# A change to a kernel

A Trainium2 kernel in raw Bass. Each change is traced through the code before it is run; then its result is given, and at the end why.

## The inputs

From the reference program:

~~~python
kernel_name = 'mk_vit_tower_postln_d1_tok_img256_r4_887709'
~~~

The reference program's inputs, by name, type and shape:

~~~text
x: float32 [4, 64, 128, 64]
L0_tok_W: float32 [64, 1152]
L0_attn_Wq: float32 [64, 64]
L0_attn_bq: float32 [64]
L0_attn_Wk: float32 [64, 64]
L0_attn_bk: float32 [64]
L0_attn_Wv: float32 [64, 64]
L0_attn_bv: float32 [64]
L0_ffn_Wq_pk: float32 [64, 512]
L0_ffn_pk_keys: float32 [2, 64, 8, 32]
L0_ffn_Wq: float32 [64, 512]
L0_ffn_keys_table: float32 [32768, 64]
L0_ffn_values_table: float32 [32768, 64]
L0_ffn_Wo: float32 [512, 64]
~~~

## The kernel

This version passes the check below.

~~~python
from contextlib import ExitStack
import concourse.bass as bass
from concourse import mybir
F32, F16, U32 = mybir.dt.float32, mybir.dt.float16, mybir.dt.uint32
ALU = mybir.AluOpType
ACT = mybir.ActivationFunctionType
AX_X = mybir.AxisListType.X
B, C, T, V = 4, 64, 128, 64
PATCH, STRIDE = 16, 8
N = T // STRIDE
S = V * N
P = 128
TPB = S // P
TILES = B * TPB
VT = P // N
D = 64
FREQS = PATCH // 2 + 1
H, NK, TOPK, DK = 8, 64, 16, 32
NKV = NK * NK
KV = 2 * D
SCALE = D ** -0.5
EPS = 1e-5
NEWTON = 3
NORM_STEPS = 4 + 3 * NEWTON
FRONT_STEPS = 3 + NORM_STEPS
ROUTE_STEPS = 17
NEG = -1e30
LOW = -3e38
SLOTS = 4
GROUP = 4
BLOCKS = [(0, 1, 16), (1, 1, 8), (2, 2, 5), (4, 4, 3), (8, 8, 1)]
CAND = sum(nr * nc_ for _, nr, nc_ in BLOCKS)
PLACES = -(-CAND // 8) * 8
MID = NKV // 2
def build(nc, x, w_tok, w_qkv, w_pk, keys, w_q, table, w_o, dft, ident_d, mask_d, iota_d, hbase_d, out):
    with ExitStack() as ctx:
        def sb(name, shape, dt=F32):
            return ctx.enter_context(nc.sbuf_tensor(name, shape, dt))
        def ps(name, shape):
            return ctx.enter_context(nc.psum_tensor(name, shape, F32))
        def sem(name):
            return ctx.enter_context(nc.semaphore(name))
        ident = sb("ident", [P, P])
        mask = sb("mask", [P, S - P + S])
        iota = sb("iota", [P, PLACES, TOPK], F16)
        hbase = sb("hbase", [P, H, TOPK])
        dftm = sb("dftm", [4 * FREQS, STRIDE])
        weff = sb("weff", [P, STRIDE, D])
        wqkv = sb("wqkv", [D + 1, 3, D])
        wpk = sb("wpk", [DK, 2 * H, D])
        keysT = sb("keysT", [DK, 2 * H, NK])
        msim = sb("msim", [D, 2 * H * NK])
        wffq = sb("wffq", [D, H * D])
        wo = sb("wo", [P, 4, D])
        k1T = sb("k1T", [D, S])
        v1 = sb("v1", [P, TPB, D])
        kT = sb("kT", [D, H, S])
        vs = sb("vs", [P, TPB, H, D])
        xin = sb("xin", [P, T * VT])
        hT = sb("hT", [D + 1, P])
        hn = sb("hn", [P, D])
        q1T = sb("q1T", [D, P])
        mask1 = sb("mask1", [P, S])
        mask2 = sb("mask2", [P, S])
        sm = sb("sm", [P, S])
        prob = sb("prob", [P, S])
        pT = sb("pT", [P, S])
        col = sb("col", [P, 16])
        y1 = sb("y1", [P, D])
        x1 = sb("x1", [P, D])
        x1c = sb("x1c", [P, D])
        x1T = sb("x1T", [D, P])
        sims = sb("sims", [P, 2, H, NK])
        rest = sb("rest", [P, 2, GROUP, NK])
        rs = sb("rs", [P, 2, GROUP, TOPK])
        ri = sb("ri", [P, 2, GROUP, TOPK], U32)
        code1 = sb("code1", [P, GROUP, TOPK])
        cs = sb("cs", [P, GROUP, CAND])
        cs2 = sb("cs2", [P, GROUP, CAND])
        cc = sb("cc", [P, GROUP, CAND])
        fs = sb("fs", [P, GROUP, TOPK])
        fd = sb("fd", [P, GROUP, TOPK])
        fe = sb("fe", [P, GROUP, TOPK])
        pos = sb("pos", [P, GROUP, TOPK], U32)
        posh = sb("posh", [P, GROUP, TOPK], F16)
        eq = sb("eq", [P, GROUP, PLACES, TOPK], F16)
        ccm = sb("ccm", [P, GROUP, PLACES, TOPK], F16)
        picked = sb("picked", [P, GROUP, TOPK])
        fsum = sb("fsum", [P, 2, GROUP])
        idx = sb("idx", [P, H, TOPK], U32)
        wgt = sb("wgt", [P, H, TOPK])
        G = sb("G", [P, SLOTS, TOPK, KV])
        wtok = G[0:4 * FREQS].rearrange("p s k (h c) -> p (s k) (h c)", c=C)
        kvn = sb("kvn", [P, KV])
        qT = sb("qT", [D, H, P])
        on = sb("on", [P, H * D])
        oT = sb("oT", [P, 4, P])
        col2 = [sb(f"col2_{i}", [P, 4]) for i in range(2)]
        colb = sb("colb", [P, 16])
        y2 = sb("y2", [P, D])
        yo = sb("yo", [P, D])
        psS = ps("psS", [P, S])
        psT = ps("psT", [P, S])
        psA = ps("psA", [P, 512])
        psK = ps("psK", [P, 512])
        psO = ps("psO", [P, 512])
        psF = ps("psF", [D, P])
        c_loaded = sem("c_loaded")
        zeroed = sem("zeroed")
        wtok_zeroed = sem("wtok_zeroed")
        prep_pe = sem("prep_pe")
        prep_act = sem("prep_act")
        x_loaded = sem("x_loaded")
        tok_done = sem("tok_done")
        hT_ready = sem("hT_ready")
        proj_done = sem("proj_done")
        qkv_ready = sem("qkv_ready")
        mask1_ready = sem("mask1_ready")
        mask2_ready = sem("mask2_ready")
        s1_done = sem("s1_done")
        s1_masked = sem("s1_masked")
        p1_ready = sem("p1_ready")
        p1T_done = sem("p1T_done")
        p1T_ready = sem("p1T_ready")
        pv1_done = sem("pv1_done")
        x1_ready = sem("x1_ready")
        x1T_done = sem("x1T_done")
        x1T_ready = sem("x1T_ready")
        sims_done = sem("sims_done")
        sims_ready = sem("sims_ready")
        fd_ready = sem("fd_ready")
        fe_ready = sem("fe_ready")
        routed = sem("routed")
        gathered = [sem(f"gathered{i}") for i in range(SLOTS)]
        weighted = sem("weighted")
        combined = sem("combined")
        kv_summed = sem("kv_summed")
        v_ready = sem("v_ready")
        kT_done = sem("kT_done")
        kT_ready = sem("kT_ready")
        qT_done = sem("qT_done")
        qT_ready = sem("qT_ready")
        s2_done = sem("s2_done")
        s2_masked = sem("s2_masked")
        p2_ready = sem("p2_ready")
        p2T_done = sem("p2T_done")
        p2T_ready = sem("p2T_ready")
        pv2_done = sem("pv2_done")
        o_ready = sem("o_ready")
        oT_done = sem("oT_done")
        oT_ready = sem("oT_ready")
        wo_done = sem("wo_done")
        y_ready = sem("y_ready")
        stored = sem("stored")
        yo_free = sem("yo_free")
        cc_ready = sem("cc_ready")
        ccm_ready = sem("ccm_ready")
        front_step = sem("front_step")
        route_step = sem("route_step")
        mix_step = sem("mix_step")
        scores_step = sem("scores_step")
        own_waits = sem("own_waits")
        back_step = sem("back_step")
        consts = [
            (ident[:], ident_d), (mask[:], mask_d), (iota[:].rearrange("p c k -> p (c k)"), iota_d),
            (hbase[:].rearrange("p h k -> p (h k)"), hbase_d), (dftm[:], dft),
            (wqkv[:], w_qkv), (wpk[:], w_pk), (keysT[:], keys), (wffq[:], w_q),
            (wo[:], w_o.rearrange("(c p) o -> p c o", p=P)),
        ]
        w_rows = w_tok.rearrange("o (r c) -> r o c", c=C)
        n_rows = 2 * FREQS
        block = ctx.enter_context(nc.Block())
        def tile_in_batch(t):
            return t % TPB
        def own(engine):
            engine.sem_inc(own_waits, 1)
        @block.sync
        def _(sp):
            def load_x(t):
                src = x[bass.ds(t, 1)].rearrange("o c s v -> (o c) s v")
                view = xin[:].rearrange("p (s v) -> p s v", v=VT)
                sp.dma_start(view[0:C], src).then_inc(x_loaded, 16)
                sp.dma_start(view[C:P, 0:T - STRIDE], src[:, STRIDE:T]).then_inc(x_loaded, 16)
                sp.dma_start(view[C:P, T - STRIDE:T],
                             src[:, T - 1:T].broadcast_to([C, STRIDE, VT])).then_inc(x_loaded, 16)
            load_x(0)
            sp.sem_inc(yo_free, 1)
            sp.wait_ge(wtok_zeroed, 1)
            sp.dma_start(wtok[0:n_rows, :, 0:C], w_rows).then_inc(c_loaded, 16)
            sp.dma_start(wtok[n_rows:2 * n_rows, :, C:P], w_rows).then_inc(c_loaded, 16)
            for dst, src in consts:
                sp.dma_start(dst, src).then_inc(c_loaded, 16)
            sp.wait_ge(tok_done, 1)
            load_x(1)
            def store(t):
                sp.wait_ge(y_ready, t + 1)
                own(sp)
                sp.dma_start(out[bass.ds(t, 1)].rearrange("o p d -> (o p) d"), yo[:]).then_inc(stored, 16)
                sp.wait_ge(stored, 16 * t + 16)
                sp.sem_inc(yo_free, 1)
            with sp.Fori(0, TILES - 2) as t:
                sp.wait_ge(tok_done, t + 2)
                own(sp)
                load_x(t + 2)
                store(t)
            store(TILES - 2)
            store(TILES - 1)
        @block.gpsimd
        def _(pool):
            nc.gpsimd.memset(vs[:], 0.0)
            nc.gpsimd.memset(kT[:], 0.0).then_inc(zeroed, 1)
            def gathers(t, first):
                for h in range(H):
                    if h % GROUP == 0:
                        pool.wait_ge(routed, 2 * t + h // GROUP + 1)
                    if not (first and h < SLOTS):
                        pool.wait_ge(combined, H * t + h - SLOTS + 1)
                    own(pool)
                    for k in range(TOPK):
                        pool.indirect_dma_start(
                            G[:, h % SLOTS, k, :], None, table,
                            bass.IndirectOffsetOnAxis(idx[:, h, k:k + 1], 0),
                        ).then_inc(gathered[h % SLOTS], 16)
            gathers(0, True)
            with pool.Fori(1, TILES) as t:
                gathers(t, False)
        @block.tensor
        def _(pe):
            def scores_T(done):
                for j in range(TPB):
                    last = pe.transpose(psT[:, j * P:(j + 1) * P], prob[:, j * P:(j + 1) * P], ident[:])
                last.then_inc(done, 1)
            pe.wait_ge(c_loaded, 16 * (2 + len(consts)))
            for o in range(D):
                pe.matmul(psS[:, o * STRIDE:(o + 1) * STRIDE], wtok[:, o, :], dftm[:], start=True, stop=True)
            for i in range(2 * H):
                last = pe.matmul(psT[0:D, i * NK:(i + 1) * NK], wpk[:, i, :], keysT[:, i, :], start=True, stop=True)
            last.then_inc(prep_pe, 1)
            pe.wait_ge(prep_act, 1)
            def front_tokens(t):
                pe.wait_ge(x_loaded, 48 * t + 48)
                xv = xin[:].rearrange("p (n s v) -> p s v n", s=STRIDE, v=VT)
                for s in range(STRIDE):
                    last = pe.matmul(psA[0:D, 0:P], weff[:, s, :], xv[:, s], start=(s == 0), stop=(s == STRIDE - 1))
                last.then_inc(tok_done, 1)
                pe.wait_ge(hT_ready, t + 1)
                pe.matmul(psA[0:D, 128:256], wqkv[:, 0, :], hT[:], start=True, stop=True)
                pe.matmul(psA[0:D, 256:384], wqkv[:, 1, :], hT[:], start=True, stop=True)
                pe.matmul(psA[:, 384:448], hT[:], wqkv[:, 2, :], start=True, stop=True)
                pe.transpose(psA[:, 448:512], hT[0:D, :], ident[0:D, 0:D]).then_inc(proj_done, 1)
            def front_attention(t):
                pe.wait_ge(qkv_ready, t + 1)
                for j in range(2):
                    last = pe.matmul(psS[:, j * 512:(j + 1) * 512], q1T[:], k1T[:, j * 512:(j + 1) * 512],
                                     start=True, stop=True)
                last.then_inc(s1_done, 1)
                pe.wait_ge(p1_ready, t + 1)
                scores_T(p1T_done)
                pe.wait_ge(p1T_ready, t + 1)
                for j in range(TPB):
                    last = pe.matmul(psA[:, 0:D], pT[:, j * P:(j + 1) * P], v1[:, j, :],
                                     start=(j == 0), stop=(j == TPB - 1))
                last.then_inc(pv1_done, 1)
            def front_scores(t):
                pe.wait_ge(x1_ready, t + 1)
                own(pe)
                pe.transpose(psA[0:D, 128:256], x1[:], ident[:]).then_inc(x1T_done, 1)
                pe.wait_ge(x1T_ready, t + 1)
                for j in range(2):
                    last = pe.matmul(psS[:, j * 512:(j + 1) * 512], x1T[:], msim[:, j * 512:(j + 1) * 512],
                                     start=True, stop=True)
                last.then_inc(sims_done, 1)
                pe.wait_ge(sims_ready, t + 1)
            def queries(t):
                for h in range(H):
                    last = pe.matmul(psT[0:D, h * P:(h + 1) * P], wffq[:, h * D:(h + 1) * D], x1T[:],
                                     start=True, stop=True)
                last.then_inc(qT_done, 1)
                pe.wait_ge(qT_ready, t + 1)
            def slot(new, old, first_tile=False):
                if old:
                    t, h = old
                    pe.wait_ge(kT_ready, H * t + h + 1)
                    for j in range(2):
                        last = pe.matmul(psS[:, j * 512:(j + 1) * 512], qT[:, h, :], kT[:, h, j * 512:(j + 1) * 512],
                                         start=True, stop=True)
                    last.then_inc(s2_done, 1)
                if new:
                    t, h = new
                    pe.wait_ge(weighted, H * t + h + 1)
                    rows = G[:, h % SLOTS].rearrange("p k d -> p (k d)")
                    for k in range(4):
                        last = pe.matmul(psK[:], ident[:], rows[:, k * 512:(k + 1) * 512], start=(k == 0), stop=(k == 3))
                    last.then_inc(combined, 1)
                if old:
                    t, h = old
                    pe.wait_ge(p2_ready, H * t + h + 1)
                    scores_T(p2T_done)
                if new:
                    t, h = new
                    pe.wait_ge(kv_summed, H * t + h + 1)
                    own(pe)
                    pe.transpose(psF[:], kvn[:, 0:D], ident[:]).then_inc(kT_done, 1)
                if old:
                    t, h = old
                    pe.wait_ge(p2T_ready, H * t + h + 1)
                    pe.wait_ge(v_ready, H * t + h + 1)
                    if not (first_tile and h == 0):
                        pe.wait_ge(o_ready, H * t + h)
                    for j in range(TPB):
                        last = pe.matmul(psO[:, h % 2 * D:(h % 2 + 1) * D], pT[:, j * P:(j + 1) * P], vs[:, j, h, :],
                                         start=(j == 0), stop=(j == TPB - 1))
                    last.then_inc(pv2_done, 1)
            def back(t):
                pe.wait_ge(o_ready, H * t + H)
                for c in range(4):
                    last = pe.transpose(psT[:, c * P:(c + 1) * P], on[:, c * P:(c + 1) * P], ident[:])
                last.then_inc(oT_done, 1)
                pe.wait_ge(oT_ready, t + 1)
                for c in range(4):
                    last = pe.matmul(psO[:, 2 * D:3 * D], oT[:, c, :], wo[:, c, :], start=(c == 0), stop=(c == 3))
                last.then_inc(wo_done, 1)
            def tile(t, first_tile=False, last_tile=False):
                for h in range(H):
                    slot((t, h), (t, h - 1) if h else None if first_tile else (t - 1, H - 1), first_tile)
                    if h == 0:
                        queries(t)
                    if h == 1 and not first_tile:
                        back(t - 1)
                    if not last_tile:
                        if h == 1:
                            front_tokens(t + 1)
                        if h == 2:
                            front_attention(t + 1)
                        if h == 3:
                            front_scores(t + 1)
            front_tokens(0)
            front_attention(0)
            front_scores(0)
            tile(0, first_tile=True)
            with pe.Fori(1, TILES - 1) as t:
                tile(t)
            tile(TILES - 1, last_tile=True)
            slot(None, (TILES - 1, H - 1))
            back(TILES - 1)
        @block.scalar
        def _(act):
            act.wait_ge(prep_pe, 1)
            nc.scalar.copy(weff[:].rearrange("p s o -> p o s"), psS[:, 0:512].rearrange("p (o s) -> p o s", s=STRIDE))
            nc.scalar.copy(msim[:], psT[0:D, :])
            act.wait_ge(zeroed, 4)
            nc.scalar.copy(hn[:], ident[:, 0:D]).then_inc(prep_act, 1)
            def mask_for(t, dst, ready):
                at = (TPB - 1) * P - tile_in_batch(t) * P
                nc.scalar.copy(dst[:], mask[:, bass.ds(at, S)]).then_inc(ready, 1)
            def front_tokens(t):
                j = tile_in_batch(t)
                mask_for(t, mask1, mask1_ready)
                act.wait_ge(tok_done, t + 1)
                nc.scalar.copy(hT[0:D, :], psA[0:D, 0:P]).then_inc(hT_ready, 1)
                act.wait_ge(proj_done, t + 1)
                nc.scalar.mul(q1T[:], psA[0:D, 128:256], SCALE)
                nc.scalar.copy(k1T[:, bass.ds(j * P, P)], psA[0:D, 256:384])
                nc.scalar.copy(v1[:, bass.ds(j, 1), :].rearrange("p o d -> p (o d)"), psA[:, 384:448])
                nc.scalar.copy(hn[:], psA[:, 448:512]).then_inc(qkv_ready, 1)
            def front_attention(t):
                act.wait_ge(s1_masked, t + 1)
                nc.scalar.activation(prob[:], sm[:], ACT.Exp, bias=col[:, 1:2], accum_out=col[:, 2:3]).then_inc(p1_ready, 1)
                act.wait_ge(p1T_done, t + 1)
                nc.scalar.copy(pT[:], psT[:]).then_inc(p1T_ready, 1)
            def front_scores(t):
                act.wait_ge(x1T_done, t + 1)
                nc.scalar.copy(x1T[:], psA[0:D, 128:256]).then_inc(x1T_ready, 1)
                act.wait_ge(sims_done, t + 1)
                nc.scalar.copy(sims[:].rearrange("p a h k -> p (a h k)"), psS[:]).then_inc(sims_ready, 1)
            def route(t, r):
                act.wait_ge(cc_ready, 2 * t + r + 1)
                nc.scalar.copy(ccm[:, :, 0:CAND, :], cc[:, :, :, None].broadcast_to([P, GROUP, CAND, TOPK])).then_inc(ccm_ready, 1)
                act.wait_ge(fd_ready, 2 * t + r + 1)
                nc.scalar.activation(fe[:], fd[:], ACT.Exp).then_inc(fe_ready, 1)
            def queries(t):
                mask_for(t, mask2, mask2_ready)
                act.wait_ge(qT_done, t + 1)
                nc.scalar.mul(qT[:].rearrange("p h q -> p (h q)"), psT[0:D, :], SCALE).then_inc(qT_ready, 1)
            def slot(new, old):
                if old:
                    t, h = old
                    c = col2[h % 2]
                    act.wait_ge(s2_masked, H * t + h + 1)
                    nc.scalar.activation(prob[:], sm[:], ACT.Exp, bias=c[:, 1:2], accum_out=c[:, 2:3]).then_inc(p2_ready, 1)
                if new:
                    t, h = new
                    act.wait_ge(kv_summed, H * t + h + 1)
                    nc.scalar.copy(vs[:, bass.ds(tile_in_batch(t), 1), h, :].rearrange("p o d -> p (o d)"),
                                   kvn[:, D:KV]).then_inc(v_ready, 1)
                if old:
                    t, h = old
                    act.wait_ge(p2T_done, H * t + h + 1)
                    nc.scalar.copy(pT[:], psT[:]).then_inc(p2T_ready, 1)
                if new:
                    t, h = new
                    act.wait_ge(kT_done, H * t + h + 1)
                    nc.scalar.copy(kT[:, h, bass.ds(tile_in_batch(t) * P, P)], psF[:]).then_inc(kT_ready, 1)
            def back(t):
                act.wait_ge(oT_done, t + 1)
                nc.scalar.copy(oT[:].rearrange("p c q -> p (c q)"), psT[:, 0:512]).then_inc(oT_ready, 1)
            def tile(t, first_tile=False, last_tile=False):
                for h in range(H):
                    slot((t, h), (t, h - 1) if h else None if first_tile else (t - 1, H - 1))
                    if h == 0:
                        queries(t)
                    if h == 1 and not first_tile:
                        back(t - 1)
                    if not last_tile:
                        if h == 1:
                            front_tokens(t + 1)
                        if h == 2:
                            front_attention(t + 1)
                        if h == 3:
                            front_scores(t + 1)
                        if h == 4 or h == 6:
                            route(t + 1, (h - 4) // 2)
            front_tokens(0)
            front_attention(0)
            front_scores(0)
            route(0, 0)
            route(0, 1)
            tile(0, first_tile=True)
            with act.Fori(1, TILES - 1) as t:
                tile(t)
            tile(TILES - 1, last_tile=True)
            slot(None, (TILES - 1, H - 1))
            back(TILES - 1)
        @block.vector
        def _(dve):
            def steps(s, per_call, call, first=0, last=None):
                k = [first]
                def link(ins):
                    k[0] += 1
                    assert k[0] <= per_call
                    ins.then_inc(s, 1)
                    dve.wait_ge(s, per_call * call + k[0])
                    return ins
                def closed():
                    assert k[0] == (per_call if last is None else last), k
                return link, closed
            nc.vector.memset(wtok, 0.0).then_inc(wtok_zeroed, 1)
            nc.vector.memset(k1T[:], 0.0).then_inc(zeroed, 1)
            nc.vector.memset(v1[:], 0.0).then_inc(zeroed, 1)
            nc.vector.memset(hT[D:D + 1, :], 1.0)
            nc.vector.memset(ccm[:], 0.0).then_inc(zeroed, 1)
            def norm(link, y, c, dst):
                link(nc.vector.bn_stats(c[:, 4:10], y[:]))
                own(dve)
                link(nc.vector.bn_aggr(c[:, 10:12], c[:, 4:10]))
                v, y0, t = c[:, 13:14], c[:, 12:13], c[:, 14:15]
                link(nc.vector.tensor_scalar(v, c[:, 11:12], EPS, None, ALU.add))
                link(nc.vector.tensor_scalar(y0.bitcast(U32), v.bitcast(U32), -0.5, float(0x5F3759DF), ALU.mult, ALU.add))
                for _ in range(NEWTON):
                    link(nc.vector.scalar_tensor_tensor(out=t, in0=v, scalar=y0, in1=y0, op0=ALU.mult, op1=ALU.mult))
                    link(nc.vector.tensor_scalar(t, t, -0.5, 1.5, ALU.mult, ALU.add))
                    link(nc.vector.tensor_scalar(y0, y0, t, None, ALU.mult))
                return nc.vector.tensor_scalar(dst[:], y[:], c[:, 10:11], c[:, 12:13], ALU.subtract, ALU.mult)
            def masked_max(link, m, c):
                own(dve)
                link(nc.vector.tensor_tensor_reduce(out=sm[:], in0=psS[:], in1=m[:], scale=1.0, scalar=LOW,
                                                    op0=ALU.add, op1=ALU.max, accum_out=c[:, 0:1]))
                return nc.vector.tensor_scalar(c[:, 1:2], c[:, 0:1], -1.0, None, ALU.mult)
            def front_attention(t):
                link, closed = steps(front_step, FRONT_STEPS, t, 0, 1)
                dve.wait_ge(s1_done, t + 1)
                dve.wait_ge(mask1_ready, t + 1)
                masked_max(link, mask1, col).then_inc(s1_masked, 1)
                closed()
            def front_scores(t):
                link, closed = steps(front_step, FRONT_STEPS, t, 1)
                dve.wait_ge(p1_ready, t + 1)
                link(nc.vector.reciprocal(col[:, 3:4], col[:, 2:3]))
                dve.wait_ge(pv1_done, t + 1)
                link(nc.vector.scalar_tensor_tensor(out=y1[:], in0=psA[:, 0:D], scalar=col[:, 3:4], in1=hn[:],
                                                    op0=ALU.mult, op1=ALU.add))
                norm(link, y1, col, x1).then_inc(x1_ready, 1)
                closed()
            rows = [(a, g) for a in range(2) for g in range(GROUP)]
            def route_keys(t, r):
                link, closed = steps(route_step, ROUTE_STEPS, 2 * t + r, 0, 6)
                if r == 0:
                    dve.wait_ge(sims_ready, t + 1)
                    own(dve)
                for a, g in rows:
                    last = nc.vector.max(rs[:, a, g, 0:8], sims[:, a, GROUP * r + g, :])
                link(last)
                own(dve)
                for a, g in rows:
                    nc.vector.max_index(ri[:, a, g, 0:8], rs[:, a, g, 0:8], sims[:, a, GROUP * r + g, :])
                for a, g in rows:
                    last = nc.vector.match_replace(rest[:, a, g, :], rs[:, a, g, 0:8], sims[:, a, GROUP * r + g, :], LOW)
                link(last)
                own(dve)
                for a, g in rows:
                    last = nc.vector.max(rs[:, a, g, 8:16], rest[:, a, g, :])
                link(last)
                own(dve)
                for a, g in rows:
                    last = nc.vector.max_index(ri[:, a, g, 8:16], rs[:, a, g, 8:16], rest[:, a, g, :])
                link(last)
                link(nc.vector.tensor_scalar(code1[:], ri[:, 1], float(NK), float(-MID), ALU.mult, ALU.add))
                def pairs(dst, row, column):
                    at = 0
                    for r0, nr, n_c in BLOCKS:
                        shape = [P, GROUP, nr, n_c]
                        ins = nc.vector.tensor_tensor(
                            dst[:, :, at:at + nr * n_c].rearrange("p g (r c) -> p g r c", c=n_c),
                            row[:, :, r0:r0 + nr, None].broadcast_to(shape),
                            column[:, :, None, 0:n_c].broadcast_to(shape), ALU.add)
                        at += nr * n_c
                    return ins
                pairs(cc, ri[:, 0], code1[:]).then_inc(cc_ready, 1)
                link(pairs(cs, rs[:, 0], rs[:, 1]))
                closed()
            def route_pairs(t, r):
                link, closed = steps(route_step, ROUTE_STEPS, 2 * t + r, 6, 11)
                own(dve)
                for g in range(GROUP):
                    last = nc.vector.max(fs[:, g, 0:8], cs[:, g, :])
                link(last)
                own(dve)
                for g in range(GROUP):
                    nc.vector.max_index(pos[:, g, 0:8], fs[:, g, 0:8], cs[:, g, :])
                for g in range(GROUP):
                    last = nc.vector.match_replace(cs2[:, g, :], fs[:, g, 0:8], cs[:, g, :], LOW)
                link(last)
                own(dve)
                for g in range(GROUP):
                    last = nc.vector.max(fs[:, g, 8:16], cs2[:, g, :])
                link(last)
                nc.vector.tensor_tensor(fd[:], fs[:], fs[:, :, 0:1].broadcast_to([P, GROUP, TOPK]),
                                        ALU.subtract).then_inc(fd_ready, 1)
                for g in range(GROUP):
                    last = nc.vector.max_index(pos[:, g, 8:16], fs[:, g, 8:16], cs2[:, g, :])
                link(last)
                link(nc.vector.tensor_copy(posh[:], pos[:]))
                closed()
            def route_rows(t, r):
                link, closed = steps(route_step, ROUTE_STEPS, 2 * t + r, 11)
                heads = slice(GROUP * r, GROUP * (r + 1))
                shape = [P, GROUP, PLACES, TOPK]
                link(nc.vector.tensor_tensor(eq[:], posh[:, :, None, :].broadcast_to(shape),
                                             iota[:, None, :, :].broadcast_to(shape), ALU.is_equal))
                dve.wait_ge(ccm_ready, 2 * t + r + 1)
                link(nc.vector.tensor_tensor(eq[:], eq[:], ccm[:], ALU.mult))
                dve.wait_ge(fe_ready, 2 * t + r + 1)
                nc.vector.tensor_reduce(fsum[:, 0, :], fe[:], AX_X, ALU.add)
                n = PLACES
                for _ in range(3):
                    n //= 2
                    link(nc.vector.tensor_tensor(eq[:, :, 0:n, :], eq[:, :, 0:n, :], eq[:, :, n:2 * n, :], ALU.add))
                nc.vector.reciprocal(fsum[:, 1, :], fsum[:, 0, :])
                link(nc.vector.tensor_reduce(picked[:], eq[:, :, 0:n, :].rearrange("p g c k -> p g k c"), AX_X, ALU.add))
                nc.vector.tensor_tensor(wgt[:, heads, :], fe[:], fsum[:, 1, :, None].broadcast_to([P, GROUP, TOPK]), ALU.mult)
                nc.vector.tensor_tensor(idx[:, heads, :], picked[:], hbase[:, heads, :], ALU.add).then_inc(routed, 1)
                closed()
            def slot(new, old, older):
                if new:
                    t, h = new
                    dve.wait_ge(routed, 2 * t + h // GROUP + 1)
                    dve.wait_ge(gathered[h % SLOTS], 16 * TOPK * (2 * t + h // SLOTS + 1))
                    g = G[:, h % SLOTS]
                    nc.vector.tensor_tensor(g, g, wgt[:, h, :, None].broadcast_to([P, TOPK, KV]), ALU.mult).then_inc(weighted, 1)
                if older:
                    t, h = older
                    c = col2[h % 2]
                    link, closed = steps(mix_step, 1, H * t + h)
                    dve.wait_ge(p2_ready, H * t + h + 1)
                    link(nc.vector.reciprocal(c[:, 3:4], c[:, 2:3]))
                    dve.wait_ge(pv2_done, H * t + h + 1)
                    nc.vector.tensor_scalar(on[:, h * D:(h + 1) * D], psO[:, h % 2 * D:(h % 2 + 1) * D], c[:, 3:4], None,
                                            ALU.mult).then_inc(o_ready, 1)
                    closed()
                if old:
                    t, h = old
                    link, closed = steps(scores_step, 1, H * t + h)
                    dve.wait_ge(s2_done, H * t + h + 1)
                    dve.wait_ge(mask2_ready, t + 1)
                    masked_max(link, mask2, col2[h % 2]).then_inc(s2_masked, 1)
                    closed()
                if new:
                    t, h = new
                    dve.wait_ge(combined, H * t + h + 1)
                    nc.vector.tensor_reduce(kvn[:], psK[:].rearrange("p (k d) -> p d k", d=KV), AX_X, ALU.add)\
                        .then_inc(kv_summed, 1)
            def back(t):
                link, closed = steps(back_step, 1 + NORM_STEPS, t)
                dve.wait_ge(wo_done, t + 1)
                link(nc.vector.tensor_tensor(y2[:], psO[:, 2 * D:3 * D], x1c[:], ALU.add))
                dve.wait_ge(yo_free, t + 1)
                norm(link, y2, colb, yo).then_inc(y_ready, 1)
                closed()
            def tile(t, first_tile=False, last_tile=False):
                for h in range(H):
                    slot((t, h), (t, h - 1) if h else None if first_tile else (t - 1, H - 1),
                         (t, h - 2) if h > 1 else None if first_tile else (t - 1, H - 2 + h))
                    if h == 1 and not first_tile:
                        back(t - 1)
                    if h == 1:
                        dve.wait_ge(x1_ready, t + 1)
                        nc.vector.tensor_copy(x1c[:], x1[:])
                    if not last_tile:
                        if h == 2:
                            front_attention(t + 1)
                        if h == 3:
                            front_scores(t + 1)
                        if h == 4 or h == 6:
                            route_keys(t + 1, (h - 4) // 2)
                            route_pairs(t + 1, (h - 4) // 2)
                        if h == 5 or h == 7:
                            route_rows(t + 1, (h - 5) // 2)
            dve.wait_ge(c_loaded, 16 * (2 + len(consts)))
            front_attention(0)
            front_scores(0)
            for r in range(2):
                route_keys(0, r)
                route_pairs(0, r)
                route_rows(0, r)
            tile(0, first_tile=True)
            with dve.Fori(1, TILES - 1) as t:
                tile(t)
            tile(TILES - 1, last_tile=True)
            slot(None, (TILES - 1, H - 1), (TILES - 1, H - 2))
            slot(None, None, (TILES - 1, H - 1))
            back(TILES - 1)
def shape_constants():
    import numpy as np
    f = np.arange(FREQS)[:, None]
    rows = []
    for half in range(2):
        angle = 2 * np.pi * f * (np.arange(STRIDE)[None, :] + STRIDE * half) / PATCH
        rows += [np.cos(angle) / np.sqrt(PATCH), -np.sin(angle) / np.sqrt(PATCH)]
    dft = np.concatenate(rows, 0).astype(np.float32)
    ident = np.eye(P, dtype=np.float32)
    strip = np.where(np.arange(2 * S - P)[None, :] <= S - P + np.arange(P)[:, None], 0.0, NEG).astype(np.float32)
    iota = np.broadcast_to(np.arange(PLACES)[None, :, None], (P, PLACES, TOPK)).reshape(P, -1).astype(np.float16)
    hbase = np.broadcast_to((MID + NKV * np.arange(H))[None, :, None], (P, H, TOPK)).reshape(P, -1).astype(np.float32)
    return dft, ident, strip, iota, hbase
def kernel(x, L0_tok_W, L0_attn_Wq, L0_attn_bq, L0_attn_Wk, L0_attn_bk, L0_attn_Wv, L0_attn_bv,
           L0_ffn_Wq_pk, L0_ffn_pk_keys, L0_ffn_Wq, L0_ffn_keys_table, L0_ffn_values_table, L0_ffn_Wo):
    import numpy as np
    import concourse.bacc as bacc
    from concourse.bass_utils import run_bass_kernel_spmd
    dft, ident, strip, iota, hbase = shape_constants()
    a = np.ascontiguousarray
    qkv = np.stack([np.concatenate([np.asarray(w), np.asarray(b)[None, :]], 0) for w, b in
                    ((L0_attn_Wq, L0_attn_bq), (L0_attn_Wk, L0_attn_bk), (L0_attn_Wv, L0_attn_bv))], 1)
    arrays = {
        "x": a(np.asarray(x).reshape(B, C, T, TPB, VT).transpose(0, 3, 1, 2, 4).reshape(TILES, C, T, VT)),
        "w_tok": a(L0_tok_W),
        "w_qkv": a(qkv),
        "w_pk": a(np.asarray(L0_ffn_Wq_pk).reshape(D, 2 * H, DK).transpose(2, 1, 0)),
        "keys": a(np.asarray(L0_ffn_pk_keys).transpose(3, 0, 2, 1).reshape(DK, 2 * H, NK)),
        "w_q": a(L0_ffn_Wq),
        "table": a(np.concatenate([np.asarray(L0_ffn_keys_table), np.asarray(L0_ffn_values_table)], 1)),
        "w_o": a(L0_ffn_Wo),
        "dft": dft, "ident_d": ident, "mask_d": strip, "iota_d": iota, "hbase_d": hbase,
    }
    nc = bacc.Bacc("TRN2", target_bir_lowering=False, num_devices=1)
    aps = {n: nc.dram_tensor(n, v.shape, mybir.dt.from_np(v.dtype), kind="ExternalInput").ap()
           for n, v in arrays.items()}
    out = nc.dram_tensor("out", (TILES, P, D), F32, kind="ExternalOutput").ap()
    build(nc, out=out, **aps)
    r = run_bass_kernel_spmd(nc, [arrays], core_ids=[0])
    return r.results[0]["out"].reshape(B, S, D)
~~~

## The check

Each version is built for the chip and then run in the instruction-level simulator with its race detector on. The run must end, and the outputs must be finite and agree with the reference within bounds. A version can fail by a data race, a semaphore race, a deadlock, NaN or inf, wrong values, a read of memory that it has not written, or a refusal by the build. The simulator fills memory that was never written with NaN and refuses most reads of bytes that still belong to an earlier tile. The race detector takes semaphore waits and drains, with what follows from them, as order. Queue order serves between TensorE's matmuls and transposes, except in the row-tile case below; on another engine it does not order a compute instruction's write after an earlier compute instruction's read, whatever the distance. It also counts as data races, when nothing orders them, two engines on one PSUM bank and 32-partition quadrant, reads included; two matmuls from different row tiles of one tiling mode into one bank and quadrant; and two Pool instructions in which different Q7 cores both read or both write the same 16 partitions, the cores being counted from each operand's start partition. A wait on an engine's compute instruction covers its earlier compute instructions. Most reads of SBUF or PSUM bytes last written under another tensor's name are refused, padding included.

## Change 1, to the kernel above

~~~diff
--- before.py
+++ after.py
@@ -28,6 +28,7 @@
 LOW = -3e38
 SLOTS = 4
 GROUP = 4
+LANES = 4
 BLOCKS = [(0, 1, 16), (1, 1, 8), (2, 2, 5), (4, 4, 3), (8, 8, 1)]
 CAND = sum(nr * nc_ for _, nr, nc_ in BLOCKS)
 PLACES = -(-CAND // 8) * 8
@@ -91,6 +92,7 @@
         wgt = sb("wgt", [P, H, TOPK])
         G = sb("G", [P, SLOTS, TOPK, KV])
         wtok = G[0:4 * FREQS].rearrange("p s k (h c) -> p (s k) (h c)", c=C)
+        part = sb("part", [P, LANES, KV])
         kvn = sb("kvn", [P, KV])
         qT = sb("qT", [D, H, P])
         on = sb("on", [P, H * D])
@@ -102,7 +104,6 @@
         psS = ps("psS", [P, S])
         psT = ps("psT", [P, S])
         psA = ps("psA", [P, 512])
-        psK = ps("psK", [P, 512])
         psO = ps("psO", [P, 512])
         psF = ps("psF", [D, P])
         c_loaded = sem("c_loaded")
@@ -132,8 +133,8 @@
         fe_ready = sem("fe_ready")
         routed = sem("routed")
         gathered = [sem(f"gathered{i}") for i in range(SLOTS)]
-        weighted = sem("weighted")
-        combined = sem("combined")
+        rows_used = sem("rows_used")
+        sum_step = sem("sum_step")
         kv_summed = sem("kv_summed")
         v_ready = sem("v_ready")
         kT_done = sem("kT_done")
@@ -214,7 +215,7 @@
                     if h % GROUP == 0:
                         pool.wait_ge(routed, 2 * t + h // GROUP + 1)
                     if not (first and h < SLOTS):
-                        pool.wait_ge(combined, H * t + h - SLOTS + 1)
+                        pool.wait_ge(rows_used, H * t + h - SLOTS + 1)
                     own(pool)
                     for k in range(TOPK):
                         pool.indirect_dma_start(
@@ -285,13 +286,6 @@
                         last = pe.matmul(psS[:, j * 512:(j + 1) * 512], qT[:, h, :], kT[:, h, j * 512:(j + 1) * 512],
                                          start=True, stop=True)
                     last.then_inc(s2_done, 1)
-                if new:
-                    t, h = new
-                    pe.wait_ge(weighted, H * t + h + 1)
-                    rows = G[:, h % SLOTS].rearrange("p k d -> p (k d)")
-                    for k in range(4):
-                        last = pe.matmul(psK[:], ident[:], rows[:, k * 512:(k + 1) * 512], start=(k == 0), stop=(k == 3))
-                    last.then_inc(combined, 1)
                 if old:
                     t, h = old
                     pe.wait_ge(p2_ready, H * t + h + 1)
@@ -373,9 +367,10 @@
                 nc.scalar.copy(x1T[:], psA[0:D, 128:256]).then_inc(x1T_ready, 1)
                 act.wait_ge(sims_done, t + 1)
                 nc.scalar.copy(sims[:].rearrange("p a h k -> p (a h k)"), psS[:]).then_inc(sims_ready, 1)
-            def route(t, r):
+            def route_keys(t, r):
                 act.wait_ge(cc_ready, 2 * t + r + 1)
                 nc.scalar.copy(ccm[:, :, 0:CAND, :], cc[:, :, :, None].broadcast_to([P, GROUP, CAND, TOPK])).then_inc(ccm_ready, 1)
+            def route_pairs(t, r):
                 act.wait_ge(fd_ready, 2 * t + r + 1)
                 nc.scalar.activation(fe[:], fd[:], ACT.Exp).then_inc(fe_ready, 1)
             def queries(t):
@@ -409,6 +404,7 @@
                     slot((t, h), (t, h - 1) if h else None if first_tile else (t - 1, H - 1))
                     if h == 0:
                         queries(t)
+                        route_pairs(t, 1)
                     if h == 1 and not first_tile:
                         back(t - 1)
                     if not last_tile:
@@ -418,13 +414,16 @@
                             front_attention(t + 1)
                         if h == 3:
                             front_scores(t + 1)
-                        if h == 4 or h == 6:
-                            route(t + 1, (h - 4) // 2)
+                        if h == 4 or h == 7:
+                            route_keys(t + 1, 0 if h == 4 else 1)
+                        if h == 5:
+                            route_pairs(t + 1, 0)
             front_tokens(0)
             front_attention(0)
             front_scores(0)
-            route(0, 0)
-            route(0, 1)
+            route_keys(0, 0)
+            route_pairs(0, 0)
+            route_keys(0, 1)
             tile(0, first_tile=True)
             with act.Fori(1, TILES - 1) as t:
                 tile(t)
@@ -560,13 +559,25 @@
                 nc.vector.tensor_tensor(wgt[:, heads, :], fe[:], fsum[:, 1, :, None].broadcast_to([P, GROUP, TOPK]), ALU.mult)
                 nc.vector.tensor_tensor(idx[:, heads, :], picked[:], hbase[:, heads, :], ALU.add).then_inc(routed, 1)
                 closed()
-            def slot(new, old, older):
+            def slot(new, old, older, meanwhile=None):
                 if new:
                     t, h = new
                     dve.wait_ge(routed, 2 * t + h // GROUP + 1)
                     dve.wait_ge(gathered[h % SLOTS], 16 * TOPK * (2 * t + h // SLOTS + 1))
-                    g = G[:, h % SLOTS]
-                    nc.vector.tensor_tensor(g, g, wgt[:, h, :, None].broadcast_to([P, TOPK, KV]), ALU.mult).then_inc(weighted, 1)
+                    link, closed = steps(sum_step, TOPK // LANES + 1, H * t + h)
+                    for k in range(TOPK):
+                        row, w, to = G[:, h % SLOTS, k, :], wgt[:, h, k:k + 1], part[:, k % LANES, :]
+                        if k < LANES:
+                            last = nc.vector.tensor_scalar(to, row, w, None, ALU.mult)
+                        else:
+                            last = nc.vector.scalar_tensor_tensor(out=to, in0=row, scalar=w, in1=to,
+                                                                  op0=ALU.mult, op1=ALU.add)
+                        if k % LANES == LANES - 1:
+                            link(last)
+                    dve.sem_inc(rows_used, 1)
+                    link(nc.vector.tensor_tensor(part[:, 0:2, :], part[:, 0:2, :], part[:, 2:4, :], ALU.add))
+                    nc.vector.tensor_tensor(kvn[:], part[:, 0, :], part[:, 1, :], ALU.add).then_inc(kv_summed, 1)
+                    closed()
                 if older:
                     t, h = older
                     c = col2[h % 2]
@@ -584,11 +595,8 @@
                     dve.wait_ge(mask2_ready, t + 1)
                     masked_max(link, mask2, col2[h % 2]).then_inc(s2_masked, 1)
                     closed()
-                if new:
-                    t, h = new
-                    dve.wait_ge(combined, H * t + h + 1)
-                    nc.vector.tensor_reduce(kvn[:], psK[:].rearrange("p (k d) -> p d k", d=KV), AX_X, ALU.add)\
-                        .then_inc(kv_summed, 1)
+                if meanwhile:
+                    meanwhile()
             def back(t):
                 link, closed = steps(back_step, 1 + NORM_STEPS, t)
                 dve.wait_ge(wo_done, t + 1)
@@ -598,8 +606,13 @@
                 closed()
             def tile(t, first_tile=False, last_tile=False):
                 for h in range(H):
+                    meanwhile = {0: lambda: route_pairs(t, 1), 1: lambda: route_rows(t, 1)}
+                    if not last_tile:
+                        meanwhile[5] = lambda: route_pairs(t + 1, 0)
+                        meanwhile[6] = lambda: route_rows(t + 1, 0)
+                        meanwhile[7] = lambda: route_keys(t + 1, 1)
                     slot((t, h), (t, h - 1) if h else None if first_tile else (t - 1, H - 1),
-                         (t, h - 2) if h > 1 else None if first_tile else (t - 1, H - 2 + h))
+                         (t, h - 2) if h > 1 else None if first_tile else (t - 1, H - 2 + h), meanwhile.get(h))
                     if h == 1 and not first_tile:
                         back(t - 1)
                     if h == 1:
@@ -610,18 +623,15 @@
                             front_attention(t + 1)
                         if h == 3:
                             front_scores(t + 1)
-                        if h == 4 or h == 6:
-                            route_keys(t + 1, (h - 4) // 2)
-                            route_pairs(t + 1, (h - 4) // 2)
-                        if h == 5 or h == 7:
-                            route_rows(t + 1, (h - 5) // 2)
+                        if h == 4:
+                            route_keys(t + 1, 0)
             dve.wait_ge(c_loaded, 16 * (2 + len(consts)))
             front_attention(0)
             front_scores(0)
-            for r in range(2):
-                route_keys(0, r)
-                route_pairs(0, r)
-                route_rows(0, r)
+            route_keys(0, 0)
+            route_pairs(0, 0)
+            route_rows(0, 0)
+            route_keys(0, 1)
             tile(0, first_tile=True)
             with dve.Fori(1, TILES - 1) as t:
                 tile(t)
~~~

### Trace

1. Hunks in the diff's order.
 - `LANES = 4` is added.
 - SBUF `part` [128, 4, 128] F32 is added, 2 KiB per partition.
 - PSUM `psK` goes.
 - Semaphores `weighted` and `combined` go; `rows_used` and `sum_step` come.
 - Pool's slot reuse wait is moved to `rows_used`.
 - PE `slot` loses the `weighted` wait, the four identity matmuls and the `combined` increment.
 - ACT `route` is split into `route_keys` and `route_pairs`, moved to h = 4, 5, 7 and to h = 0 of the next tile, with a matching prologue.
 - DVE `slot` sums the 16 rows itself in `part`, writes `kvn` at its start, drops the later `psK` reduce and gains `meanwhile`.
 - DVE `tile` and the prologue place the routing stages at h = 4, 5, 6, 7, 0, 1.

2. Does the count of `sum_step` agree? `steps(sum_step, TOPK // LANES + 1, H * t + h)` allows 5 per call. Links fall at k = 3, 7, 11, 15 and at the `part[:, 0:2, :]` add, which makes 5. `closed()` holds. Call 0 waits for 1 to 5, call 1 for 6 to 10, and call 63 up to 320 for tile 7, h = 7 if TILES were 8; with the real TILES = 4*8 = 32 the last is 1280. It closes.

3. Are the new DVE operands legal? `row` is [128, 128] F32, `w` is a [128, 1] F32 pointer scalar, and `to` is [128, 128]. All are in SBUF from partition 0, so no input starts in a differing quadrant. `to` as both in1 and output has identical element addresses. The halving add reads `part[:, 0:2]` in place and `part[:, 2:4]`, which is disjoint. `part` grows SBUF by 2048 bytes per partition.

4. Is the SBUF total near the limit? Large items in bytes: G 32768, vs 16384, kT 32768, mask 7680, iota 2 bytes * PLACES * 16. CAND = 16+8+10+12+8 = 54, so PLACES = 56 and iota is 1792. eq and ccm are 4*56*16*2 = 7168 each. xin 8192. mask1, mask2, sm, prob, pT, k1T, msim, sims are 4096 each, or 32768. wpk 4096, keysT 4096, v1 2048, qT 4096, weff 2048, wffq 2048, oT 2048, on 2048, rest 2048. The rest is a few KiB each at most. The sum is around 185 KB against about 208 KiB usable, so the growth fits. PSUM only shrinks.

5. Do the lanes of `part` race with themselves? k = 4 reads and writes lane 0, written at k = 0, and the link on k = 3 waits `sum_step` 1 first, covering k = 0 to 2. The same holds at k = 8 and 12. The final `kvn` add reads lanes 0 and 1 after link 5.

6. Does the next slot's k = 0 write to lane 0 race with the `kvn` add's read? DVE needs a wait between them. In tile 0, h = 0, both `old` and `older` are None, but `meanwhile` runs `route_pairs(0, 1)`, whose first link waits on a later DVE instruction and so covers the add. In tile 0, h = 1 the `masked_max` link does it. In later slots the `mix_step` link does it. This closes.

7. Is `rows_used` early? `dve.sem_inc(rows_used, 1)` is a sequencer increment, which by itself is not a completion signal, but the link on k = 15 has just waited for `sum_step`. All 16 reads of G are finished. Pool at head 4 of tile 0 waits for 1, and at (t, h) for 8t+h-3, the right count for the head that used the slot before.

8. Do the moved routing stages deadlock? Heads 0 to 3 of tile 0 need `routed` 1, set in the prologue. Heads 4 to 7 need 2, set by `route_rows(0, 1)` in DVE slot 1, before slot 4. ACT `route_pairs(t, 1)` at h = 0 waits `fd_ready` from DVE's `meanwhile` of slot 0, whose earlier waits need only PE and ACT work placed before it. ACT `route_keys` at h = 7 waits for `cc_ready` from DVE slot 7. At h = 5, `fd_ready` comes from slot 5. No cycle appears.

9. Are the routing buffers protected? `cc` is rewritten by `route_keys(t+1, 1)` at h = 7, after `route_rows(t+1, 0)` at h = 6 waited `ccm_ready`. `fd` is rewritten after the previous `fe_ready` wait. ACT rewrites `ccm` after `cc_ready`, which follows the linked reads of `ccm`. `idx` heads 4 to 7 are rewritten in slot 1, after slot (t-1, 7) waited for its gathers. These close.

10. Which orders went with `combined`? `kvn` has two outside readers: PE `pe.transpose(psF[:], kvn[:, 0:D], ident[:]).then_inc(kT_done, 1)` and the ACT copy of `kvn[:, D:KV]` into `vs` with `v_ready`. Before the change DVE wrote `kvn` for head h+1 after `combined` h+2. PE issued those matmuls after the transpose of head h and after `kT_ready` h+1, which ACT raises after its `v_ready` copy. So both reads were ordered before the overwrite.

11. What orders the overwrite now? Tile 0, DVE slot 0: `kvn` add increments `kv_summed` to 1, then `route_pairs(0, 1)` waits only on `route_step`. Slot 1 waits `routed` 1, `gathered[1]` 256 and `sum_step` 6 to 10, then writes `kvn` for head 1. No wait on `kT_done`, `v_ready` or `kT_ready`, nor on anything raised after them, lies between. `gathered[1]` comes from Pool, whose first four heads wait only on `routed`. The PE transpose of head 0 waits only `kv_summed` 1.

12. Could a later wait hide this? In slot 1 the `s2_done` wait of head 0 does imply `kT_ready` 1, but it stands after the new `kvn` write. For a middle trip, after slot 4 DVE has waited `s2_done` of head 3, which PE raises before it transposes head 4's `kvn`. `route_keys(t+1, 0)` waits `sims_ready`, raised in h = 3. Slot 5 then waits `routed`, `gathered[1]`, `sum_step` and writes `kvn`. That pair is unordered too. After h = 2 and 3, `s1_done` and `pv1_done` do order it, so only some heads are covered.

13. Are PSUM reuses affected? PE rewrites psS for s2 of head h after `p2_ready` of h-1, which follows DVE's read. psF is rewritten after the next s2's `kT_ready` wait. `sm` is rewritten after `p2_ready` in `older`. These close.

14. Weighing: a write-after-read pair on `kvn` between DVE and both PE and ACT is unordered on every schedule, first in tile 0 between head 0's readers and head 1's write. No build fault or stall was found ahead of it. Lost or mixed values would be a consequence, met after the race itself. The forecast is a data race.

Verdict before the run: it fails with a data race (chance of passing: 3 in 100).

### Result

The version failed with a data race.

~~~text
RaceCondition: Single-core race (core 0)
WRITE(kvn) without proper synchronization with prior op READ(kvn) which is Activation instruction #17, but this WRITE is only synchronized with Activation instructions through #15.
Prior Instruction I-1918 : ACT TensorCopy wait:S[kv_summed]>=1 out=[dt.float32@vs_set:[[4096, 128], [1, 64]]] in=[dt.float32@kvn_set+64:[[128, 128], [1, 64]]]  update:S[v_ready]++1
Current Instruction I-2646 : DVE TensorTensor wait:S[sum_step]>=10 out=[dt.float32@kvn_set:[[128, 128], [1, 128]]] in=[dt.float32@part_set:[[512, 128], [1, 128]], dt.float32@part_set+128:[[512, 128], [1, 128]]] op=AluOpType.add  update:S[kv_summed]++1
~~~

## Trying a fix

Steps 10 to 12 found it: the message pairs ACT's `kvn[:, D:KV]` copy, its instruction #17, with the DVE `kvn` add after `sum_step` 10, head 1 of tile 0, synchronized only through #15. The add needs `kT_ready` of every earlier head, which covers the PE transpose too.

~~~diff
--- before.py
+++ after.py
@@ -577,4 +577,6 @@
                     dve.sem_inc(rows_used, 1)
                     link(nc.vector.tensor_tensor(part[:, 0:2, :], part[:, 0:2, :], part[:, 2:4, :], ALU.add))
+                    if old:
+                        dve.wait_ge(kT_ready, H * t + h)
                     nc.vector.tensor_tensor(kvn[:], part[:, 0, :], part[:, 1, :], ALU.add).then_inc(kv_summed, 1)
                     closed()
~~~

ACT raises `kT_ready` after its `v_ready` copy and after `kT_done`, so the count `H * t + h` puts both readers of every earlier head before the write. Only head 0 of tile 0 has no `old`, and needs no wait. The new edge could stall, but the DVE work that the previous head's transpose and copies need is all placed before this slot. A second race behind the first, in the moved routing or in `part`, is the main risk. Chance of passing: 88 in 100.

The patched version passed the check.

The pass confirms that the wait on `kT_ready` orders ACT's and PE's reads of `kvn` before the overwrite; no deadlock or further race showed. The patched version was not run on a chip. It cures the fault and keeps the change. It orders more than the race needs: the write also waits for ACT's copy of `psF` into `kT`, which never reads `kvn`. Waiting for `v_ready` and `kT_done` at the same count would avoid that.

## Why change 1 failed

The deciding rule is that of the check, and the Trainium skill's architecture page agrees: engines run in parallel, and unsynchronised access to the same memory is a real hazard. Before the change the wait on `combined` protected `kvn`, as step 10 traces. A chip is therefore exposed to corrupted keys or values, although actual overlap depends on timing and was not run.

The trace in hindsight. The forecast was right and its cause is the real one. Step 11 decided it. The result settles the ACT pair; the message does not name the PE transpose pair, which rests on the code. The patched version orders both.

Step 12 is false in "After h = 2 and 3, s1_done and pv1_done do order it". `s1_done` orders head 2's readers, but PE raises `pv1_done` in its `h == 2` stage, before head 3's transpose, so head 3's readers are unordered too.

Step 4 is false in "xin 8192": VT is 128 // 16 = 8, so `T * VT` is 1024 floats, 4096 bytes. The tensors of the changed kernel then add up to 182,144 bytes per partition before any padding, and the fit stands.

Step 8 is false in "need only PE and ACT work placed before it": DVE slot 0 also waits for `gathered[0]`, which Pool's gathers raise. Those gathers need only counts of `routed` and `rows_used` that DVE raised in earlier stages, so its finding of no cycle stands.

To carry over. When a change removes a cross-engine round trip such as `weighted`/`combined`, list every buffer whose overwrite was ordered by it, and find for each reader a remaining order to the next write, such as a wait before the write for an increment that comes after the read.
